# A change to a kernel

A Trainium2 kernel in Tile. Each change is traced through the code before it is run; then its result is given, and at the end why.

## The inputs

From the reference program:

~~~python
kernel_name = 'mk_adaln_d1_jaxref_r4_ba4b26'
_drawn_inputs = setup_inputs
def setup_inputs(seed: int=0):
    np.random.seed(seed)
    _w = jnp.asarray
    def _L0_attn_setup():
        import jax, jax.numpy as jnp
        import numpy as np
        NUM_HEADS = 16
        key = jax.random.key(seed)
        k1, k2, k3, k4 = jax.random.split(key, 4)
        B, N, D = (4, 512, 256)
        inputs = jax.random.normal(k1, (B, N, D), dtype=jnp.float32)
        w_in = jax.random.normal(k2, (3 * D, D), dtype=jnp.float32) * D ** (-0.5)
        w_out = jax.random.normal(k3, (D, D), dtype=jnp.float32) * D ** (-0.5)
        b_out = jax.random.normal(k4, (D,), dtype=jnp.float32) * 0.02
        return {'inputs': inputs, 'w_in': w_in, 'w_out': w_out, 'b_out': b_out}
    _L0_attn_in = _L0_attn_setup()
    def _L0_ffn_setup():
        import jax, jax.numpy as jnp
        import numpy as np
        DIM = 256
        def _reference_tuple_inner(x, W_r, W_k, W_v, mu_r, mu_k):
            B, T, C = x.shape
            x_prev = jnp.concatenate([jnp.zeros((B, 1, C), x.dtype), x[:, :-1, :]], axis=1)
            xr = mu_r * x + (1.0 - mu_r) * x_prev
            xk = mu_k * x + (1.0 - mu_k) * x_prev
            r = jax.nn.sigmoid(jnp.einsum('btc,dc->btd', xr, W_r))
            k = jnp.einsum('btc,dc->btd', xk, W_k)
            k_act = jnp.square(jax.nn.relu(k))
            out = r * jnp.einsum('btc,dc->btd', k_act, W_v)
            new_state = x[:, -1, :]
            return (out, new_state)
        key = jax.random.key(seed)
        ks = jax.random.split(key, 6)
        B, T, C = (8, 512, DIM)
        x = jax.random.normal(ks[0], (B, T, C), dtype=jnp.float32)
        s = 1.0 / np.sqrt(C)
        W_r = jax.random.uniform(ks[1], (C, C), jnp.float32, -s, s)
        W_k = jax.random.uniform(ks[2], (C, C), jnp.float32, -s, s)
        W_v = jax.random.uniform(ks[3], (C, C), jnp.float32, -s, s)
        mu_r = jax.random.uniform(ks[4], (C,), jnp.float32)
        mu_k = jax.random.uniform(ks[5], (C,), jnp.float32)
        return {'x': x, 'W_r': W_r, 'W_k': W_k, 'W_v': W_v, 'mu_r': mu_r, 'mu_k': mu_k}
    _L0_ffn_in = _L0_ffn_setup()
    _L0_c = _w((lambda *s: np.random.randn(*s).astype(np.float32) * 0.05)(8, 256))
    _L0_wmod = _w((lambda *s: np.random.randn(*s).astype(np.float32) * 0.05)(256, 6 * 256) * 256 ** (-0.5))
    _d = {'L0_attn_inputs': _L0_attn_in['inputs'], 'L0_attn_w_in': _L0_attn_in['w_in'], 'L0_attn_w_out': _L0_attn_in['w_out'], 'L0_attn_b_out': _L0_attn_in['b_out'], 'L0_ffn_W_r': _L0_ffn_in['W_r'], 'L0_ffn_W_k': _L0_ffn_in['W_k'], 'L0_ffn_W_v': _L0_ffn_in['W_v'], 'L0_ffn_mu_r': _L0_ffn_in['mu_r'], 'L0_ffn_mu_k': _L0_ffn_in['mu_k'], 'L0_c': _L0_c, 'L0_wmod': _L0_wmod}
    _x0 = _d['L0_attn_inputs']
    _d['L0_attn_inputs'] = jax.random.normal(jax.random.fold_in(jax.random.key(seed), 1), (8, 1024, 256), dtype=_x0.dtype)
    del _x0
    return _d
def setup_inputs(seed=0):
    import zlib
    import numpy as np
    out = dict(_drawn_inputs(seed))
    spreads = {}
    factors = {'L0_attn_b_out': 25.454,
     'L0_ffn_W_r': 8.0,
     'L0_ffn_W_k': 3.02,
     'L0_ffn_W_v': 2.769,
     'L0_ffn_mu_r': 8.0,
     'L0_ffn_mu_k': 5.006}
    for name, (base, spread) in spreads.items():
        noise = np.random.default_rng([zlib.crc32(name.encode()), seed]).standard_normal(out[name].shape)
        drawn = base * np.exp(spread * noise) if base else spread * noise
        out[name] = jnp.asarray(drawn.astype(out[name].dtype))
    for name, factor in factors.items():
        out[name] = (out[name] * factor).astype(out[name].dtype)
    return out
~~~

## The kernel

This version passes the check below.

~~~python
from contextlib import ExitStack
import concourse.bass as bass
import concourse.tile as tile
from concourse import mybir
from concourse.masks import make_identity
from concourse._compat import with_exitstack
F32 = mybir.dt.float32
AF = mybir.ActivationFunctionType
ALU = mybir.AluOpType
AX = mybir.AxisListType
PSUM = bass.MemoryType.PSUM
P = 128
B, N, D = 8, 1024, 256
H, HD = 16, 16
DC = D // P
CW = 512
NC = N // CW
NT = CW // P
HG = 4
NG = H // HG
ST = 32
SP = 8
EPS = 1e-5
SCALE = HD**-0.5
MASKED = -1e30
LOWEST = -3e38
VW = H * (HD + 1) + ST - HD - 1
KEPT = 2 * NG
STEPS = (
    [(0, i, True) for i in range(NT)]
    + [(1, i, False) for i in range(NT)]
    + [(1, i, True) for i in range(NT)]
)
@with_exitstack
def adaln_block(
    ctx: ExitStack,
    tc: tile.TileContext,
    x: bass.AP,
    wqk: bass.AP,
    wv: bass.AP,
    wo: bass.AP,
    b_out: bass.AP,
    w_r: bass.AP,
    w_k: bass.AP,
    w_v: bass.AP,
    mu_r: bass.AP,
    mu_k: bass.AP,
    cT: bass.AP,
    wmod: bass.AP,
    out: bass.AP,
):
    nc = tc.nc
    const = ctx.enter_context(tc.tile_pool(name="const", bufs=1))
    sb = ctx.enter_context(tc.tile_pool(name="sb", bufs=1))
    dram = ctx.enter_context(tc.tile_pool(name="dram", bufs=1, space=bass.MemoryType.DRAM))
    ps_t = ctx.enter_context(tc.tile_pool(name="ps_t", bufs=3, space=PSUM))
    ps_s = ctx.enter_context(tc.tile_pool(name="ps_s", bufs=3, space=PSUM))
    ps_o = ctx.enter_context(tc.tile_pool(name="ps_o", bufs=1, space=PSUM))
    ps_f = ctx.enter_context(tc.tile_pool(name="ps_f", bufs=1, space=PSUM))
    def bank(name):
        return ps_f.tile([P, CW], F32, tag="f", name=name)
    A = {(b, c): {} for b in range(B) for c in range(NC)}
    G = [dict() for _ in range(B)]
    U = [dict() for _ in range(B * NG)]
    def tokens(ap, b, c):
        return ap[b, c * CW : (c + 1) * CW, :].rearrange("(t p) d -> p t d", p=P)
    def load_xa(b, c):
        A[b, c]["xa"] = sb.tile([P, NT, D], F32, tag="xa", name=f"xa{b}_{c}")
        nc.sync.dma_start(A[b, c]["xa"], tokens(x, b, c))
    load_xa(0, 0)
    def load(ap, cols, name):
        t = const.tile([P, DC, cols], F32, tag=name, name=name)
        nc.sync.dma_start(t, ap.rearrange("(c p) e -> p c e", p=P))
        return t
    scT = load(cT, B, "scT")
    wqk_sb = const.tile([P, DC, 2 * D], F32, tag="wqk_sb", name="wqk_sb")
    for c in range(DC):
        padded = sb.tile([P, 2 * H, ST], F32, tag="h", bufs=2, name=f"padded{c}")
        nc.sync.dma_start(
            padded, wqk[c * P : (c + 1) * P, :].rearrange("p (h e) -> p h e", e=ST)
        )
        nc.vector.tensor_copy(
            wqk_sb[:, c, :].rearrange("p (h e) -> p h e", e=HD), padded[:, :, :HD]
        )
    wv_sb = load(wv, D, "wv_sb")
    wgate = const.tile([P, DC, 2, D], F32, tag="wgate", name="wgate")
    for n, k in enumerate((2, 5)):
        nc.sync.dma_start(
            wgate[:, :, n, :],
            wmod[:, k * D : (k + 1) * D].rearrange("(c p) e -> p c e", p=P),
        )
    wo_sb = load(wo, D, "wo_sb")
    wr_sb = load(w_r, D, "wr_sb")
    wk_sb = load(w_k, D, "wk_sb")
    wfv_sb = load(w_v, D, "wfv_sb")
    mus = const.tile([P, 2, DC], F32, tag="mus", name="mus")
    for n, mu in enumerate((mu_r, mu_k)):
        nc.sync.dma_start(mus[:, n, :], mu.rearrange("(c p) -> p c", p=P))
    b_bc = const.tile([P, D], F32, tag="b_bc", name="b_bc")
    nc.sync.dma_start(b_bc, b_out.partition_broadcast(P))
    ident = const.tile([P, P], F32, tag="ident", name="ident")
    make_identity(nc, ident)
    mask = const.tile([P, CW], F32, tag="mask", name="mask")
    nc.gpsimd.memset(mask, 0.0)
    nc.gpsimd.affine_select(
        out=mask[:, CW - P :],
        in_=mask[:, CW - P :],
        pattern=[[-1, P]],
        compare_op=ALU.is_ge,
        fill=MASKED,
        base=0,
        channel_multiplier=1,
    )
    m_half = const.tile([P, NT], F32, tag="m_half", name="m_half")
    nc.gpsimd.memset(m_half, -0.5)
    q_of, k_of = [], []
    for u in range(KEPT):
        q_of.append(const.tile([P, N], F32, tag=f"q{u}", name=f"q{u}"))
        k_of.append(const.tile([P, N], F32, tag=f"k{u}", name=f"k{u}"))
        (nc.vector if u % 2 else nc.gpsimd).memset(k_of[u], 1.0)
        (nc.gpsimd if u % 2 else nc.vector).memset(q_of[u], 0.0)
    zeros = const.tile([HG, P], F32, tag="zeros", name="zeros")
    nc.gpsimd.memset(zeros, 0.0)
    v_of = []
    for n in range(2 * NC):
        v_of.append(const.tile([P, NT, VW], F32, tag=f"v{n}", name=f"v{n}"))
        (nc.vector if n % 2 else nc.gpsimd).memset(
            v_of[n].rearrange("p t e -> p (t e)"), 1.0
        )
    def row_of(t):
        return t.rearrange("(j s) n -> j s n", s=ST)[:, HD, :]
    def v_tile(b, i):
        return v_of[(b * NC + i // NT) % (2 * NC)][:, i % NT]
    modT = const.tile([P, 4, DC, B], F32, tag="modT", name="modT")
    sg = const.tile([P, DC, B], F32, tag="sg", name="sg")
    nc.scalar.activation(sg, scT, AF.Tanh, scale=0.5)
    nc.vector.tensor_scalar(sg, sg, 1.0, 0.5, ALU.add, ALU.mult)
    nc.vector.tensor_mul(scT, scT, sg)
    pm = bank("pm")
    for n, k in enumerate((0, 1, 3, 4)):
        wm = sb.tile([P, DC, D], F32, tag="h", bufs=2, name=f"wm{n}")
        nc.sync.dma_start(
            wm, wmod[:, k * D : (k + 1) * D].rearrange("(c p) e -> p c e", p=P)
        )
        for f in range(DC):
            at = (n * DC + f) * B
            for c in range(DC):
                nc.tensor.matmul(
                    pm[:, at : at + B],
                    wm[:, c, f * P : (f + 1) * P],
                    scT[:, c, :],
                    start=(c == 0),
                    stop=(c == DC - 1),
                )
    nc.vector.tensor_copy(modT.rearrange("p k f b -> p (k f b)"), pm[:, : 4 * DC * B])
    for n in (1, 3):
        nc.vector.tensor_scalar_add(modT[:, n], modT[:, n], 1.0)
    SHIFT_A, SCALE_A, SHIFT_B, SCALE_B = range(4)
    def gates(b):
        scb = sb.tile([P, DC, P], F32, tag="over", bufs=2, name=f"scb{b}")
        nc.gpsimd.tensor_copy(scb, scT[:, :, b : b + 1].to_broadcast([P, DC, P]))
        pg = bank(f"pg{b}")
        for c in range(DC):
            nc.tensor.matmul(
                pg,
                scb[:, c, :],
                wgate[:, c].rearrange("p n e -> p (n e)"),
                start=(c == 0),
                stop=(c == DC - 1),
            )
        both = sb.tile([P, 2, 2 * D], F32, tag="h", bufs=2, name=f"gates{b}")
        sign, gate = both[:, 0, :], both[:, 1, :]
        nc.vector.tensor_scalar(sign, pg, 0.0, 2.0, ALU.is_ge, ALU.mult)
        nc.scalar.activation(gate, pg, AF.Abs)
        nc.gpsimd.tensor_scalar_max(gate, gate, 0.25)
        nc.vector.scalar_tensor_tensor(gate, sign, -1.0, gate, ALU.add, ALU.mult)
        nc.vector.tensor_scalar_mul(gate[:, D:], gate[:, D:], 0.5)
        G[b]["wo"] = sb.tile([P, DC, D], F32, tag="wob", bufs=2, name=f"wob{b}")
        G[b]["wv"] = sb.tile([P, DC, D], F32, tag="wvb", bufs=2, name=f"wvb{b}")
        G[b]["bias"] = sb.tile([P, D], F32, tag="biasb", bufs=2, name=f"biasb{b}")
        for n, (to, of) in enumerate(((G[b]["wo"], wo_sb), (G[b]["wv"], wfv_sb))):
            for c in range(DC):
                nc.gpsimd.tensor_mul(
                    to[:, c, :], of[:, c, :], gate[:, n * D : (n + 1) * D]
                )
        nc.gpsimd.tensor_mul(G[b]["bias"], b_bc, gate[:, :D])
    def halves(f):
        return [lambda: f(0), lambda: f(1)]
    def statistics(xt, S, tag, half):
        if half == 0:
            S["st"] = sb.tile([P, NT, 6], F32, tag="st", bufs=2, name=f"st{tag}")
            S["mv"] = sb.tile([P, NT, 2], F32, tag="mv", bufs=2, name=f"mv{tag}")
            S["rs"] = sb.tile([P, NT], F32, tag="rs", bufs=2, name=f"rs{tag}")
        st, mv, rs = S["st"], S["mv"], S["rs"]
        for t in (2 * half, 2 * half + 1):
            nc.vector.bn_stats(st[:, t, :], xt[:, t, :])
            nc.vector.bn_aggr(mv[:, t, :], st[:, t, :])
        if half:
            nc.vector.tensor_scalar_add(rs, mv[:, :, 1], EPS)
            nc.gpsimd.tensor_tensor(rs, rs, m_half, ALU.pow)
    def normalise(xt, S, tag, half):
        if half == 0:
            S["h"] = sb.tile([P, NT, D], F32, tag="h", bufs=2, name=f"h{tag}")
        for t in (2 * half, 2 * half + 1):
            nc.vector.tensor_scalar(
                S["h"][:, t, :],
                xt[:, t, :],
                S["mv"][:, t, 0:1],
                S["rs"][:, t : t + 1],
                ALU.subtract,
                ALU.mult,
            )
    def transposed(h, to, b, d, shift, scale, name):
        pt = bank(name)
        for t in range(NT):
            nc.tensor.transpose(
                pt[:, t * P : (t + 1) * P], h[:, t, d * P : (d + 1) * P], ident
            )
        nc.scalar.activation(
            to,
            pt,
            AF.Identity,
            bias=modT[:, shift, d, b : b + 1],
            scale=modT[:, scale, d, b : b + 1],
        )
    def rows(to, lhs, rhs, ts):
        for n, t in enumerate(ts):
            for d in range(DC):
                nc.tensor.matmul(
                    to[:, n * D : (n + 1) * D],
                    lhs[:, d, t * P : (t + 1) * P],
                    rhs[:, d, :],
                    start=(d == 0),
                    stop=(d == DC - 1),
                )
    def prep(b, c):
        S = A[b, c]
        def stats(half):
            statistics(S["xa"], S, f"a{b}_{c}", half)
        def norm(half):
            normalise(S["xa"], S, f"a{b}_{c}", half)
            if half == 0:
                return
            nxt = b * NC + c + 1
            if nxt < B * NC:
                load_xa(nxt // NC, nxt % NC)
        def turn(d):
            if d == 0:
                S["hT"] = sb.tile([P, DC, CW], F32, tag="hT", name=f"hT{b}_{c}")
            transposed(S["h"], S["hT"][:, d, :], b, d, SHIFT_A, SCALE_A, f"pta{b}_{c}_{d}")
        def qk(n, half):
            pq = bank(f"pq{b}_{c}_{n}_{half}")
            at = n * D + half * P
            for d in range(DC):
                nc.tensor.matmul(
                    pq,
                    wqk_sb[:, d, at : at + P],
                    S["hT"][:, d, :],
                    start=(d == 0),
                    stop=(d == DC - 1),
                )
            w = sb.tile([P, CW], F32, tag="qk", bufs=2, name=f"qk{b}_{c}_{n}_{half}")
            if n == 0:
                nc.scalar.mul(w, pq, SCALE)
            else:
                nc.scalar.copy(w, pq)
            for g2 in range(2):
                to = (q_of, k_of)[n][(b * NG + 2 * half + g2) % KEPT]
                if n == 0:
                    nc.sync.dma_start(
                        row_of(to)[:, c * CW : (c + 1) * CW].rearrange(
                            "j (t q) -> j t q", q=P
                        ),
                        zeros.unsqueeze(1).to_broadcast([HG, NT, P]),
                    )
                for j in range(HG):
                    nc.sync.dma_start(
                        to[j * ST : j * ST + HD, c * CW : (c + 1) * CW],
                        w[(g2 * HG + j) * HD : (g2 * HG + j + 1) * HD, :],
                    )
        def v(t0):
            pv = bank(f"pv{b}_{c}_{t0}")
            rows(pv, S["hT"], wv_sb, (t0, t0 + 1))
            to = v_of[(b * NC + c) % (2 * NC)]
            nc.scalar.copy(
                to[:, t0 : t0 + 2, : H * (HD + 1)].rearrange(
                    "p t (h e) -> p t h e", e=HD + 1
                )[:, :, :, :HD],
                pv.rearrange("p (t h e) -> p t h e", t=2, e=HD),
            )
        return [
            *halves(stats),
            *halves(norm),
            lambda: turn(0),
            lambda: turn(1),
            *[lambda n=n, half=half: qk(n, half) for half in range(2) for n in range(2)],
            lambda: v(0),
            lambda: v(2),
        ]
    def maxima(u, k, half):
        c, i, diagonal = STEPS[k]
        V = U[u]
        q, kk = q_of[u % KEPT], k_of[u % KEPT]
        t = NT - 1 - i if diagonal else i
        n = (t + 1) * P if diagonal else CW
        k0 = c * CW if diagonal else 0
        q0 = c * CW + t * P
        if ("max", c) not in V:
            V["max", c] = sb.tile([P, HG * NT], F32, tag="max", bufs=3, name=f"max{u}_{c}")
        mx = V["max", c]
        js = (2 * half, 2 * half + 1)
        pp = [ps_s.tile([P, CW], F32, tag="s", name=f"pp{u}_{k}_{j}") for j in js]
        def products():
            for n2, j in enumerate(js):
                rs = slice(j * ST, (j + 1) * ST)
                nc.tensor.matmul(
                    pp[n2][:, :n],
                    q[rs, q0 : q0 + P],
                    kk[rs, k0 : k0 + n],
                    start=True,
                    stop=True,
                )
        def largest():
            for n2, j in enumerate(js):
                to = mx[:, t * HG + j : t * HG + j + 1]
                if not diagonal:
                    nc.vector.tensor_reduce(to, pp[n2], AX.X, ALU.max)
                    continue
                nc.vector.tensor_tensor_reduce(
                    out=pp[n2][:, :n],
                    in0=pp[n2][:, :n],
                    in1=mask[:, CW - n :],
                    scale=1.0,
                    scalar=to if c else LOWEST,
                    op0=ALU.add,
                    op1=ALU.max,
                    accum_out=to,
                )
        return products, largest
    def subtract(u, c):
        V = U[u]
        pt = bank(f"pmx{u}_{c}")
        for t in range(NT):
            nc.tensor.transpose(
                pt[:HG, t * P : (t + 1) * P], V["max", c][:, t * HG : (t + 1) * HG], ident
            )
        row = sb.tile([HG, CW], F32, tag="mrow", name=f"mrow{u}_{c}")
        nc.scalar.mul(row, pt[:HG, :], -1.0)
        nc.sync.dma_start(row_of(q_of[u % KEPT])[:, c * CW : (c + 1) * CW], row)
    def weights(u, k, half):
        c, i, diagonal = STEPS[k]
        V = U[u]
        q, kk = q_of[u % KEPT], k_of[u % KEPT]
        lo = i * P if diagonal else 0
        k0 = (c * NT + i) * P if diagonal else i * P
        js = (2 * half, 2 * half + 1)
        pw = [ps_t.tile([P, CW], F32, tag="t", name=f"pw{u}_{k}_{j}") for j in js]
        def products():
            for n2, j in enumerate(js):
                rs = slice(j * ST, (j + 1) * ST)
                nc.tensor.matmul(
                    pw[n2][:, lo:],
                    kk[rs, k0 : k0 + P],
                    q[rs, c * CW + lo : (c + 1) * CW],
                    start=True,
                    stop=True,
                )
        def exponentials():
            w = sb.tile([P, 2, CW], F32, tag="w", bufs=4, name=f"w{u}_{k}_{half}")
            for n2 in range(2):
                nc.scalar.activation(w[:, n2, lo:], pw[n2][:, lo:], AF.Exp)
            if diagonal:
                nc.gpsimd.affine_select(
                    out=w[:, :, lo : lo + P],
                    in_=w[:, :, lo : lo + P],
                    pattern=[[0, 2], [1, P]],
                    compare_op=ALU.is_ge,
                    fill=0.0,
                    base=0,
                    channel_multiplier=-1,
                )
            V["w", k, half] = w
        return products, exponentials
    def attend(u, k):
        c, i, diagonal = STEPS[k]
        V = U[u]
        b, g = divmod(u, NG)
        lo = i * P if diagonal else 0
        kt = c * NT + i if diagonal else i
        first, last = kt == 0, kt == (c + 1) * NT - 1
        if first:
            V["po", c] = ps_o.tile([P, CW], F32, tag="o", name=f"po{u}_{c}")
        for half in range(2):
            w = V.pop(("w", k, half))
            for n2 in range(2):
                j = 2 * half + n2
                nc.tensor.matmul(
                    V["po", c][j * ST : (j + 1) * ST, lo:],
                    v_tile(b, kt)[:, (g * HG + j) * (HD + 1) :][:, :ST],
                    w[:, n2, lo:],
                    start=first,
                    stop=last,
                )
        if last:
            V["o", c] = sb.tile([P, CW], F32, tag="o", bufs=3, name=f"o{u}_{c}")
            nc.scalar.copy(V["o", c], V["po", c])
    def gather(u, c):
        V = U[u]
        b, g = divmod(u, NG)
        S = A[b, c]
        if g == 0:
            S["oT"] = sb.tile([P, DC, CW], F32, tag=f"oT{c}", bufs=2, name=f"oT{b}_{c}")
        if g % 2 == 0:
            S["sums"] = dram.tile([2 * HG, CW], F32, tag="sums", bufs=4, name=f"sums{u}_{c}")
        nc.sync.dma_start(
            S["sums"][(g % 2) * HG : (g % 2 + 1) * HG, :], row_of(V["o", c])
        )
        for j in range(HG):
            at = (g % 2) * HG * HD + j * HD
            nc.sync.dma_start(
                S["oT"][at : at + HD, g // 2, :], V["o", c][j * ST : j * ST + HD, :]
            )
    def spread_sums(b, c, d):
        S = A[b, c]
        S["few", d] = sb.tile([2 * HG * SP, CW // SP], F32, tag="few", bufs=2, name=f"few{b}_{c}_{d}")
        nc.sync.dma_start(S["few", d], S["sums"].rearrange("h (s q) -> (h s) q", s=SP))
    def invert(b, c, d):
        S = A[b, c]
        few = S["few", d]
        nc.vector.reciprocal(few, few)
        over = dram.tile([2 * HG, CW], F32, tag="over", bufs=4, name=f"over{b}_{c}_{d}")
        nc.sync.dma_start(over.rearrange("h (s q) -> (h s) q", s=SP), few)
        S["over", d] = sb.tile([P, CW], F32, tag="over", bufs=2, name=f"ov{b}_{c}_{d}")
        for h in range(2 * HG):
            nc.sync.dma_start(
                S["over", d][h * HD : (h + 1) * HD, :],
                over[h, :].partition_broadcast(HD),
            )
    def divide(b, c, d):
        S = A[b, c]
        nc.gpsimd.tensor_mul(S["oT"][:, d, :], S["oT"][:, d, :], S["over", d])
    def post(b, c):
        S = A[b, c]
        before = {}
        def load_xb():
            S["x"] = sb.tile([P, NT, D], F32, tag="xb", bufs=2, name=f"xb{b}_{c}")
            nc.sync.dma_start(S["x"], tokens(x, b, c))
        def bias():
            for t in range(NT):
                nc.gpsimd.tensor_add(S["x"][:, t, :], S["x"][:, t, :], G[b]["bias"])
        def flat(t0):
            return S["x"][:, t0 : t0 + 2, :].rearrange("p t e -> p (t e)")
        def project(t0):
            py = bank(f"py{b}_{c}_{t0}")
            rows(py, S["oT"], G[b]["wo"], (t0, t0 + 1))
            nc.vector.tensor_add(flat(t0), flat(t0), py)
        def stats(half):
            statistics(S["x"], S, f"b{b}_{c}", half)
        def norm(half):
            normalise(S["x"], S, f"b{b}_{c}", half)
        def turn(d):
            if d == 0:
                S["h2T"] = sb.tile([P, DC, CW + 1], F32, tag="h2T", name=f"h2T{b}_{c}")
                if c == 0:
                    nc.gpsimd.memset(S["h2T"][:, :, 0:1], 0.0)
                else:
                    nc.gpsimd.tensor_copy(S["h2T"][:, :, 0:1], A[b, 0]["edge"])
            to = S["h2T"][:, d, 1:]
            transposed(S["h"], to, b, d, SHIFT_B, SCALE_B, f"ptb{b}_{c}_{d}")
        def mix():
            if c == 0:
                S["edge"] = sb.tile([P, DC, 1], F32, tag="edge", name=f"edge{b}")
                nc.gpsimd.tensor_copy(S["edge"], S["h2T"][:, :, CW:])
            S["step"] = sb.tile([P, DC, CW], F32, tag="step", name=f"step{b}_{c}")
            S["mix"] = sb.tile([P, DC, CW], F32, tag="mix", name=f"mix{b}_{c}")
            for d in range(DC):
                nc.gpsimd.tensor_sub(
                    S["step"][:, d, :], S["h2T"][:, d, 1:], S["h2T"][:, d, :CW]
                )
        def mixed(n):
            for d in range(DC):
                nc.vector.scalar_tensor_tensor(
                    (S["mix"], S["step"])[n][:, d, :],
                    S["step"][:, d, :],
                    mus[:, n, d : d + 1],
                    S["h2T"][:, d, :CW],
                    ALU.mult,
                    ALU.add,
                )
        def receptance(t0):
            pr = bank(f"pr{b}_{c}_{t0}")
            rows(pr, S["mix"], wr_sb, (t0, t0 + 1))
            r = sb.tile([P, CW], F32, tag="r", bufs=2, name=f"r{b}_{c}_{t0}")
            nc.scalar.activation(r, pr, AF.Tanh, scale=0.5)
            S["r", t0] = r
        def key(e):
            pk = bank(f"pk{b}_{c}_{e}")
            for d in range(DC):
                nc.tensor.matmul(
                    pk,
                    wk_sb[:, d, e * P : (e + 1) * P],
                    S["step"][:, d, :],
                    start=(d == 0),
                    stop=(d == DC - 1),
                )
            if e == 0:
                S["ka"] = sb.tile([P, DC, CW], F32, tag="mix", name=f"ka{b}_{c}")
            ka = S["ka"][:, e, :]
            nc.scalar.activation(ka, pk, AF.Relu)
            nc.gpsimd.tensor_mul(ka, ka, ka)
        def value(t0):
            pv = bank(f"pkv{b}_{c}_{t0}")
            rows(pv, S["ka"], G[b]["wv"], (t0, t0 + 1))
            r = S["r", t0]
            nc.vector.scalar_tensor_tensor(r, r, 1.0, pv, ALU.add, ALU.mult)
            nc.gpsimd.tensor_add(flat(t0), flat(t0), r)
            if t0:
                nc.sync.dma_start(tokens(out, b, c), S["x"])
        def both(*fs):
            def f():
                for g in fs:
                    g()
            return f
        return [
            load_xb,
            *([lambda: gates(b)] if c == 0 else []),
            bias,
            lambda: project(0),
            both(lambda: project(2), lambda: stats(0)),
            lambda: stats(1),
            *halves(norm),
            lambda: turn(0),
            lambda: turn(1),
            mix,
            lambda: mixed(0),
            both(lambda: receptance(0), lambda: mixed(1)),
            lambda: receptance(2),
            lambda: key(0),
            lambda: key(1),
            lambda: value(0),
            lambda: value(2),
        ]
    soon = []
    def step(uT, uS, k, now, fill):
        for half in range(2):
            pT = weights(uT, k, half) if uT is not None else None
            pS = maxima(uS, k, 1 - half) if uS is not None else None
            for p in (pT, pS):
                if p:
                    p[0]()
            for p in (pT, pS):
                if p:
                    p[1]()
            if half == 0:
                while soon and soon[0][0] <= now:
                    soon.pop(0)[1]()
                for f in fill:
                    f()
        done = (uT, k - 1) if k else (uT - 1 if uT else -1, len(STEPS) - 1)
        if uT is not None and done[0] >= 0:
            attend(*done)
            c, i, diagonal = STEPS[done[1]]
            if diagonal and i == NT - 1:
                soon.append((now + 1, lambda: gather(done[0], c)))
                b, g = divmod(done[0], NG)
                if g % 2:
                    soon.append((now + 2, lambda: spread_sums(b, c, g // 2)))
                    soon.append((now + 4, lambda: invert(b, c, g // 2)))
                    soon.append((now + 6, lambda: divide(b, c, g // 2)))
        if uS is not None and k in (NT - 1, len(STEPS) - 1):
            soon.append((now + 1, lambda: subtract(uS, 0 if k == NT - 1 else 1)))
        soon.sort(key=lambda z: z[0])
    def spread(lists):
        slots = [[] for _ in range(NG * len(STEPS))]
        for items, over in lists:
            for n, f in enumerate(items):
                slots[n * over // len(items)].append(f)
        return slots
    n_units = B * NG
    now = 0
    for f in prep(0, 0) + prep(0, 1):
        f()
    for k in range(len(STEPS)):
        step(None, 0, k, now, [])
        now += 1
    for b in range(B):
        before = prep(b + 1, 0) + prep(b + 1, 1) if b + 1 < B else []
        after = post(b - 1, 0) + post(b - 1, 1) if b else []
        n_fill = NG * len(STEPS)
        slots = spread([(after, n_fill - 1), (before, n_fill - len(STEPS) - 1)])
        for g in range(NG):
            u = b * NG + g
            for k in range(len(STEPS)):
                step(u, u + 1 if u + 1 < n_units else None, k, now, slots[g * len(STEPS) + k])
                now += 1
    attend(n_units - 1, len(STEPS) - 1)
    for _, f in soon:
        f()
    gather(n_units - 1, 1)
    spread_sums(B - 1, 1, 1)
    invert(B - 1, 1, 1)
    divide(B - 1, 1, 1)
    for f in post(B - 1, 0) + post(B - 1, 1):
        f()
def kernel(
    L0_attn_inputs,
    L0_attn_w_in,
    L0_attn_w_out,
    L0_attn_b_out,
    L0_ffn_W_r,
    L0_ffn_W_k,
    L0_ffn_W_v,
    L0_ffn_mu_r,
    L0_ffn_mu_k,
    L0_c,
    L0_wmod,
):
    import numpy as np
    import concourse.bacc as bacc
    from concourse.bass_utils import run_bass_kernel_spmd
    w_in = np.asarray(L0_attn_w_in)
    qk = np.zeros((2, H, ST, D), w_in.dtype)
    qk[:, :, :HD] = w_in[: 2 * D].reshape(2, H, HD, D)
    given = {
        "x": L0_attn_inputs,
        "wqk": qk.reshape(2 * H * ST, D).T,
        "wv": w_in[2 * D :].T,
        "wo": np.asarray(L0_attn_w_out).T,
        "b_out": L0_attn_b_out,
        "w_r": np.asarray(L0_ffn_W_r).T,
        "w_k": np.asarray(L0_ffn_W_k).T,
        "w_v": np.asarray(L0_ffn_W_v).T,
        "mu_r": L0_ffn_mu_r,
        "mu_k": L0_ffn_mu_k,
        "cT": np.asarray(L0_c).T,
        "wmod": L0_wmod,
    }
    nc = bacc.Bacc("TRN2", target_bir_lowering=False, num_devices=1)
    arrays, args = {}, []
    for name, a in given.items():
        a = np.ascontiguousarray(a)
        arrays[f"in_{name}"] = a
        args.append(
            nc.dram_tensor(
                f"in_{name}", a.shape, mybir.dt.from_np(a.dtype), kind="ExternalInput"
            ).ap()
        )
    args.append(nc.dram_tensor("out_0", (B, N, D), F32, kind="ExternalOutput").ap())
    with tile.TileContext(nc) as tc:
        adaln_block(tc, *args)
    r = run_bass_kernel_spmd(nc, [arrays], core_ids=[0])
    return r.results[0]["out_0"]
~~~

## The check

Each version is built for the chip and then run in the instruction-level simulator with its race detector on. The run must end, and the outputs must be finite and agree with the reference within bounds. A version can fail by a data race, a semaphore race, a deadlock, NaN or inf, wrong values, a read of memory that it has not written, or a refusal by the build. The simulator fills memory that was never written with NaN and refuses most reads of bytes that still belong to an earlier tile. Tile gives a tile its slot at its first write; tiles of one tag take their slots in the order in which the code first writes them, while other ready work may be reordered; a deadlock over slots is found when the kernel is built.

## Change 1, to the kernel above

~~~diff
--- before.py
+++ after.py
@@ -25,6 +25,7 @@
 MASKED = -1e30
 LOWEST = -3e38
 VW = H * (HD + 1) + ST - HD - 1
+LAG = 10
 KEPT = 2 * NG
 STEPS = (
     [(0, i, True) for i in range(NT)]
@@ -73,15 +74,26 @@
         nc.sync.dma_start(t, ap.rearrange("(c p) e -> p c e", p=P))
         return t
     scT = load(cT, B, "scT")
+    wm = []
+    for n, k in enumerate((0, 1, 3, 4)):
+        wm.append(sb.tile([P, DC, D], F32, tag="w", bufs=4, name=f"wm{n}"))
+        if n < 2:
+            nc.sync.dma_start(
+                wm[n], wmod[:, k * D : (k + 1) * D].rearrange("(c p) e -> p c e", p=P)
+            )
+    padded = []
+    for c in range(DC):
+        padded.append(
+            sb.tile([P, 2 * H, ST], F32, tag=("step", "mix")[c], name=f"padded{c}")
+        )
+        nc.sync.dma_start(
+            padded[c], wqk[c * P : (c + 1) * P, :].rearrange("p (h e) -> p h e", e=ST)
+        )
+    for n, k in ((2, 3), (3, 4)):
+        nc.sync.dma_start(
+            wm[n], wmod[:, k * D : (k + 1) * D].rearrange("(c p) e -> p c e", p=P)
+        )
     wqk_sb = const.tile([P, DC, 2 * D], F32, tag="wqk_sb", name="wqk_sb")
-    for c in range(DC):
-        padded = sb.tile([P, 2 * H, ST], F32, tag="h", bufs=2, name=f"padded{c}")
-        nc.sync.dma_start(
-            padded, wqk[c * P : (c + 1) * P, :].rearrange("p (h e) -> p h e", e=ST)
-        )
-        nc.vector.tensor_copy(
-            wqk_sb[:, c, :].rearrange("p (h e) -> p h e", e=HD), padded[:, :, :HD]
-        )
     wv_sb = load(wv, D, "wv_sb")
     wgate = const.tile([P, DC, 2, D], F32, tag="wgate", name="wgate")
     for n, k in enumerate((2, 5)):
@@ -100,33 +112,23 @@
     nc.sync.dma_start(b_bc, b_out.partition_broadcast(P))
     ident = const.tile([P, P], F32, tag="ident", name="ident")
     make_identity(nc, ident)
-    mask = const.tile([P, CW], F32, tag="mask", name="mask")
-    nc.gpsimd.memset(mask, 0.0)
-    nc.gpsimd.affine_select(
-        out=mask[:, CW - P :],
-        in_=mask[:, CW - P :],
-        pattern=[[-1, P]],
-        compare_op=ALU.is_ge,
-        fill=MASKED,
-        base=0,
-        channel_multiplier=1,
-    )
     m_half = const.tile([P, NT], F32, tag="m_half", name="m_half")
     nc.gpsimd.memset(m_half, -0.5)
     q_of, k_of = [], []
     for u in range(KEPT):
         q_of.append(const.tile([P, N], F32, tag=f"q{u}", name=f"q{u}"))
         k_of.append(const.tile([P, N], F32, tag=f"k{u}", name=f"k{u}"))
-        (nc.vector if u % 2 else nc.gpsimd).memset(k_of[u], 1.0)
-        (nc.gpsimd if u % 2 else nc.vector).memset(q_of[u], 0.0)
+    def clear_strips(us):
+        for u in us:
+            (nc.gpsimd if u % 2 else nc.vector).memset(q_of[u], 0.0)
+            (nc.gpsimd if u % 2 else nc.vector).memset(k_of[u], 1.0)
     zeros = const.tile([HG, P], F32, tag="zeros", name="zeros")
-    nc.gpsimd.memset(zeros, 0.0)
     v_of = []
     for n in range(2 * NC):
         v_of.append(const.tile([P, NT, VW], F32, tag=f"v{n}", name=f"v{n}"))
-        (nc.vector if n % 2 else nc.gpsimd).memset(
-            v_of[n].rearrange("p t e -> p (t e)"), 1.0
-        )
+    def clear_v(ns):
+        for n in ns:
+            nc.gpsimd.memset(v_of[n].rearrange("p t e -> p (t e)"), 1.0)
     def row_of(t):
         return t.rearrange("(j s) n -> j s n", s=ST)[:, HD, :]
     def v_tile(b, i):
@@ -136,25 +138,23 @@
     nc.scalar.activation(sg, scT, AF.Tanh, scale=0.5)
     nc.vector.tensor_scalar(sg, sg, 1.0, 0.5, ALU.add, ALU.mult)
     nc.vector.tensor_mul(scT, scT, sg)
-    pm = bank("pm")
-    for n, k in enumerate((0, 1, 3, 4)):
-        wm = sb.tile([P, DC, D], F32, tag="h", bufs=2, name=f"wm{n}")
-        nc.sync.dma_start(
-            wm, wmod[:, k * D : (k + 1) * D].rearrange("(c p) e -> p c e", p=P)
-        )
-        for f in range(DC):
-            at = (n * DC + f) * B
-            for c in range(DC):
-                nc.tensor.matmul(
-                    pm[:, at : at + B],
-                    wm[:, c, f * P : (f + 1) * P],
-                    scT[:, c, :],
-                    start=(c == 0),
-                    stop=(c == DC - 1),
-                )
-    nc.vector.tensor_copy(modT.rearrange("p k f b -> p (k f b)"), pm[:, : 4 * DC * B])
-    for n in (1, 3):
-        nc.vector.tensor_scalar_add(modT[:, n], modT[:, n], 1.0)
+    def modulation(n0):
+        pm = bank(f"pm{n0}")
+        for n in (n0, n0 + 1):
+            for f in range(DC):
+                at = ((n - n0) * DC + f) * B
+                for c in range(DC):
+                    nc.tensor.matmul(
+                        pm[:, at : at + B],
+                        wm[n][:, c, f * P : (f + 1) * P],
+                        scT[:, c, :],
+                        start=(c == 0),
+                        stop=(c == DC - 1),
+                    )
+        nc.vector.tensor_copy(
+            modT[:, n0 : n0 + 2].rearrange("p k f b -> p (k f b)"), pm[:, : 2 * DC * B]
+        )
+        nc.vector.tensor_scalar_add(modT[:, n0 + 1], modT[:, n0 + 1], 1.0)
     SHIFT_A, SCALE_A, SHIFT_B, SCALE_B = range(4)
     def gates(b):
         scb = sb.tile([P, DC, P], F32, tag="over", bufs=2, name=f"scb{b}")
@@ -541,10 +541,10 @@
             lambda: value(2),
         ]
     soon = []
-    def step(uT, uS, k, now, fill):
+    def step(T, T1, S, now, fill):
         for half in range(2):
-            pT = weights(uT, k, half) if uT is not None else None
-            pS = maxima(uS, k, 1 - half) if uS is not None else None
+            pT = weights(*T, half) if T else None
+            pS = maxima(*S, 1 - half) if S else None
             for p in (pT, pS):
                 if p:
                     p[0]()
@@ -556,51 +556,90 @@
                     soon.pop(0)[1]()
                 for f in fill:
                     f()
-        done = (uT, k - 1) if k else (uT - 1 if uT else -1, len(STEPS) - 1)
-        if uT is not None and done[0] >= 0:
-            attend(*done)
-            c, i, diagonal = STEPS[done[1]]
+        if T1:
+            attend(*T1)
+            c, i, diagonal = STEPS[T1[1]]
             if diagonal and i == NT - 1:
-                soon.append((now + 1, lambda: gather(done[0], c)))
-                b, g = divmod(done[0], NG)
+                soon.append((now + 1, lambda: gather(T1[0], c)))
+                b, g = divmod(T1[0], NG)
                 if g % 2:
                     soon.append((now + 2, lambda: spread_sums(b, c, g // 2)))
                     soon.append((now + 4, lambda: invert(b, c, g // 2)))
                     soon.append((now + 6, lambda: divide(b, c, g // 2)))
-        if uS is not None and k in (NT - 1, len(STEPS) - 1):
-            soon.append((now + 1, lambda: subtract(uS, 0 if k == NT - 1 else 1)))
+        if S and S[1] in (NT - 1, len(STEPS) - 1):
+            soon.append((now + 1, lambda: subtract(S[0], STEPS[S[1]][0])))
         soon.sort(key=lambda z: z[0])
-    def spread(lists):
-        slots = [[] for _ in range(NG * len(STEPS))]
-        for items, over in lists:
-            for n, f in enumerate(items):
-                slots[n * over // len(items)].append(f)
-        return slots
-    n_units = B * NG
-    now = 0
-    for f in prep(0, 0) + prep(0, 1):
+    n_fill = NG * len(STEPS)
+    order = []
+    for b in range(B):
+        gs = range(b * NG, (b + 1) * NG)
+        if b < B - 1:
+            order += [(u, k) for u in gs for k in range(len(STEPS))]
+        else:
+            order += [(u, k) for u in gs for k in range(NT)]
+            order += [(u, k) for u in gs for k in range(NT, len(STEPS))]
+    slots = [[] for _ in range(len(order) + LAG)]
+    def fill(items, first, last):
+        for n, f in enumerate(items):
+            slots[first + n * (last - first) // len(items)].append(f)
+    first = prep(0, 0)
+    second = prep(0, 1)
+    fill(second[:8], 0, 4)
+    fill(first[8:] + second[8:], 4, LAG)
+    fill([lambda: modulation(2)], 2, 3)
+    for b in range(B):
+        at = LAG + b * n_fill
+        if 0 < b:
+            n = n_fill - 1 if b < B - 1 else 5 * n_fill // 8
+            fill(post(b - 1, 0) + post(b - 1, 1), at, at + n)
+        if b < B - 1:
+            fill(prep(b + 1, 0) + prep(b + 1, 1), at, at + n_fill - LAG - 1)
+        else:
+            fill(post(b, 0), at + n_fill // 2 + 2, at + n_fill)
+    clear_strips([0, 1])
+    nc.gpsimd.memset(zeros, 0.0)
+    for f in first[:2]:
         f()
-    for k in range(len(STEPS)):
-        step(None, 0, k, now, [])
-        now += 1
-    for b in range(B):
-        before = prep(b + 1, 0) + prep(b + 1, 1) if b + 1 < B else []
-        after = post(b - 1, 0) + post(b - 1, 1) if b else []
-        n_fill = NG * len(STEPS)
-        slots = spread([(after, n_fill - 1), (before, n_fill - len(STEPS) - 1)])
-        for g in range(NG):
-            u = b * NG + g
-            for k in range(len(STEPS)):
-                step(u, u + 1 if u + 1 < n_units else None, k, now, slots[g * len(STEPS) + k])
-                now += 1
-    attend(n_units - 1, len(STEPS) - 1)
+    modulation(0)
+    for f in first[2:4]:
+        f()
+    for c in range(DC):
+        nc.scalar.copy(
+            wqk_sb[:, c, :].rearrange("p (h e) -> p h e", e=HD), padded[c][:, :, :HD]
+        )
+    for f in first[4:8]:
+        f()
+    mask = const.tile([P, CW], F32, tag="mask", name="mask")
+    nc.gpsimd.memset(mask, 0.0)
+    nc.gpsimd.affine_select(
+        out=mask[:, CW - P :],
+        in_=mask[:, CW - P :],
+        pattern=[[-1, P]],
+        compare_op=ALU.is_ge,
+        fill=MASKED,
+        base=0,
+        channel_multiplier=1,
+    )
+    clear_v([0, 1])
+    clear_strips(range(2, KEPT))
+    clear_v([2, 3])
+    for now, f in enumerate(slots):
+        step(
+            order[now - LAG] if now >= LAG else None,
+            order[now - LAG - 1] if now > LAG else None,
+            order[now] if now < len(order) else None,
+            now,
+            f,
+        )
+    now = len(slots)
+    attend(*order[-1])
     for _, f in soon:
         f()
-    gather(n_units - 1, 1)
+    gather(B * NG - 1, 1)
     spread_sums(B - 1, 1, 1)
     invert(B - 1, 1, 1)
     divide(B - 1, 1, 1)
-    for f in post(B - 1, 0) + post(B - 1, 1):
+    for f in post(B - 1, 1):
         f()
 def kernel(
     L0_attn_inputs,
~~~

### Trace

1. Hunks in order.
- `LAG = 10`: distance in slots between `maxima` and `weights`.
- `wm[0..3]` move to tag `w` (bufs=4); `padded[0]`, `padded[1]` move to tags `step`, `mix` (bufs=1); the copy into `wqk_sb` leaves.
- `mask` moves down; the memsets of `q_of`, `k_of`, `v_of`, `zeros` become `clear_strips`, `clear_v` and a later line.
- `modulation(n0)`: one bank of tag `f` per call, `modT[:, n0:n0+2]`.
- `step(T, T1, S, ...)`: explicit (unit, step) pairs.
- New `order`, 394 `slots`, `fill`, a new prologue, `post(7, 0)` inside the loop.

2. Prep list indices: 0-1 stats, 2-3 norm, 4-5 turn, 6 `qk(0,0)`, 7 `qk(1,0)`, 8 `qk(0,1)`, 9 `qk(1,1)`, 10-11 `v`. The prologue runs `first[0:8]`. `fill(second[:8], 0, 4)` places item n at slot n*4//8: stats slot 0, norm slot 1, `turn(0)`, `turn(1)` slot 2, two `qk` slot 3. `fill(first[8:] + second[8:], 4, LAG)` places item n at 4 + n*6//8: 4, 4, 5, 6, 7, 7, 8, 9. So `first[8]`, `first[9]` sit in slot 4, `first[10]` in 5, `first[11]` in 6.

3. Tag `hT` has one slot: `sb` is `bufs=1` and the line is `S["hT"] = sb.tile([P, DC, CW], F32, tag="hT", ...)`. `hT0_0` is written in the prologue. `hT0_1` is first written in slot 2 by the `nc.scalar.activation` of `transposed`. `hT0_0` is still read in slots 4 to 6 by the matmuls of `qk(0,1)`, `qk(1,1)`, `v(0)`, `v(2)`. A tile is released after all its accessors, so the activation into `hT0_1` cannot run until the matmuls of `pv0_0_2` finish. Other ready work may be reordered, so this alone is not yet a cycle. Do those matmuls need anything that comes after the activation?

4. They need a bank: `bank` is `ps_f.tile([P, CW], F32, tag="f")` and `ps_f` has `bufs=1`. First writes of tag `f` in code order: `pm0`, `pta0_0_0`, `pta0_0_1`, `pq0_0_0_0`, `pq0_0_1_0`, then slot 2 `pta0_1_0`, `pta0_1_1`, `pm2`, slot 3 `pq0_1_0_0`, `pq0_1_1_0`, slot 4 `pmx0_0`, `pq0_0_0_1`, `pq0_0_1_1`, then `pv0_0_0`, `pv0_0_2`. Tiles of one tag are first written in this order.
- `pta0_1_0` takes the bank with its four transposes; its only reader is `nc.scalar.activation(to, pt, ...)` with `to = S["hT"][:, d, :]` of `hT0_1`.
- That activation waits for the slot of `hT`, held by `hT0_0`.
- `hT0_0` is released after the matmuls into `pq0_0_0_1` through `pv0_0_2`.
- `pq0_0_0_1` must be written after `pta0_1_0` and needs the single bank, freed only by that activation.
The chain returns to its start. No reordering breaks it, since the order inside tag `f` is fixed. In the old code `prep(0, 0) + prep(0, 1)` ran all twelve items of chunk 0 before `turn` of chunk 1; this interleaving is new. The finding is a cycle over slots on every schedule.

5. Space. Tag `w` is sized by `[P, 2, CW]` = 4 KiB; `wm` is 2·256·4 = 2 KiB. `padded` is 32·32·4 = 4 KiB, equal to `step` and `mix` at 2·512·4. No tag grows and PSUM stays at 3+3+1+1 = 8 banks. A refusal for space is not raised by the change.

6. Tags `w`, `step`, `mix`. Four `wm` fill four slots; `wm[0:2]` are released by `modulation(0)`, `wm[2:4]` by `modulation(2)` in slot 2, and the first `w` tile is written in slot 10. `padded` is released by the prologue's `nc.scalar.copy`, long before the first `mix`. ScalarE may copy SBUF to SBUF in fp32. These close, apart from `pm2` standing behind `pta0_1_0` in step 4.

7. `modulation`. For n0=0, `at` = 0, 8, 16, 24, width 8, total 32 = `2 * DC * B`. Each group's two matmuls end before the next `start`; the Trainium skill, "PSUM — Partial Sum Buffer", states that a first matmul clears the bits and leaves the data, so finished columns survive. `modT[:, 1]` and `modT[:, 3]` get the +1. `turn` of prep reads indices 0, 1 after `modulation(0)`; indices 2, 3 are first read in `post`, after slot 2. Values agree with the old block.

8. Strips. `clear_strips([0, 1])` and the `zeros` memset precede `first[6]`, `first[7]`, which write strips `2*0 + g2` = 0, 1. `clear_strips(range(2, KEPT))` precedes slot 4, where strips 2, 3 are first loaded. `clear_v` precedes `v(0)` in slot 5, and `mask` precedes slot 0. `maxima(0, k)`: k=0..3 reads chunk 0 from the prologue; k=4 in slot 4 reads `q` columns 512.. written in slot 3. Unit 2 starts in slot 24, after slots 4 and 7. `attend(0, 0)` in slot 11 follows the `v` items, the last in slot 9. Every such read has its writer earlier in the code.

9. Lag. `subtract(u, 0)` is queued at 12u+3 and runs in 12u+4; `weights(u, 0)` runs in 12u+10. `subtract(u, 1)` runs in 12u+12; `weights(u, 4)` in 12u+14. For batch 7 (base 336), `subtract(31, 0)` runs in 352 against `weights` in 358, and `subtract(28, 1)` in 360 against 362. The subtraction comes first each time.

10. Batch boundary. `prep(1)` fills slots 10 + n*37//24, the last `qk` (n=21) in 42 and the last `v` in 45; `maxima(4, 0)` runs in 48. `post(0, 0)` starts at 58. `attend(3, 11)` runs in slot 58, `divide(0, 1, 1)` in 64; `project` of chunk 1 is item 21 of 35, slot 58 + 21·47//35 = 86. `divide(0, 0, 1)` ran in 56, before `project(0)` at 62. Ordered.

11. Last batch. `post(6)` spans 346 to 375, `post(7, 0)` starts at 346+24+2 = 372. `attend(31, 3)` is order index 351, slot 362, so `divide(7, 0, 1)` runs in 368. The two posts overlap in 372 to 375: `gates(7)` in 373, `value(2)` of (6,1) at 346 + 34·30//35 = 375. Tag `xb` has two slots: `xb6_0` was released at its store, `xb6_1` and `xb7_0` coexist. Tag `r` of (7,0) is written after 375. `wvb` with two slots holds batches 6 and 7. No second cycle shows here.

12. Weighing. The values, spaces and first reads traced in steps 5 to 11 close. The fault of steps 3 and 4 is certain on every schedule: `pta0_1_0` holds the one bank of tag `f` until `hT0_1` is written, `hT0_1` needs the one slot of `hT`, and `hT0_0` is held for `pq0_0_0_1`, which needs that bank. A deadlock over slots is found at the build, ahead of any simulated fault. The forecast is a deadlock reported when the kernel is built.

Verdict before the run: it deadlocks (chance of passing: 4 in 100).

### Result

The version deadlocked.

~~~text
DeadlockException: Deadlock detected!
Tile pta0_1_1_301 (needed by I-302, InstMatmult from kernel.py::216) is waiting for a slot of tag 'f' of pool 'ps_f' (bufs=1); all of that tag's slots are held by pta0_1_0_295.
Tile hT0_1_294 (needed by I-300, InstActivation from kernel.py::219) is waiting for a slot of tag 'hT' of pool 'sb' (bufs=1); all of that tag's slots are held by hT0_0_181.
Tile xa2_0_1454 (needed by I-1455, InstDMACopy from kernel.py::70) is waiting for a slot of tag 'xa' of pool 'sb' (bufs=1); all of that tag's slots are held by xa1_1_690.
Tile xb1_0_4546 (needed by I-4547, InstDMACopy from kernel.py::447) is waiting for a slot of tag 'xb' of pool 'sb' (bufs=2); all of that tag's slots are held by xb0_0_2421, xb0_1_3515.
Tile ha1_1_1384 (needed by I-1385, InstTensorScalarPtr from kernel.py::205) is waiting for a slot of tag 'h' of pool 'sb' (bufs=2); all of that tag's slots are held by ha0_1_275, ha1_0_654.
If the tiles on a line above must be live at the same time, raise bufs= for their tag or give some of them another tag.
  line 688, in kernel: with tile.TileContext(nc) as tc:
~~~

## Trying a fix

Steps 3 and 4 found it: pta0_1_0 holds the slot of tag 'f', I-300 waits to write hT0_1, and hT0_0 holds tag 'hT'. A repair can issue first[8:] before second's turns; a second hT buffer would nearly exhaust SBUF.

~~~diff
--- before.py
+++ after.py
@@ -586,5 +586,6 @@
     second = prep(0, 1)
     fill(second[:8], 0, 4)
-    fill(first[8:] + second[8:], 4, LAG)
+    fill(first[8:], 0, 2)
+    fill(second[8:], 4, LAG)
     fill([lambda: modulation(2)], 2, 3)
     for b in range(B):
~~~

The four remaining readers of hT0_0 now sit in slots 0, 0, 1 and 1, ahead of both turns in slot 2, so the bank order no longer crosses the hT order. Their strips and v tiles are cleared before the loop. The rest of second lands in slots 4, 5, 7 and 8, before unit 2 and the lagged attend need it. No tile grows. The remaining risk is a hidden fault in the last batch's new order. Chance of passing: 88 in 100.

The patched version passed the check.

The run confirms that the cycle is gone and that the lag, the memsets and the last batch, all left as in change 1, hide no second fault that the check finds; it was not made on a chip. The patch cures the fault. It gives up the spread of chunk 0's last four items over slots 4 to 6, now placed in slots 0 and 1. `bufs=2` on `hT` is another place, for 4 KiB more per partition, which no printed run tested.

## Why change 1 failed

The rule that decides the case is the check's own: tiles of one tag are first written in code order. A tile that waits for its slot therefore also holds back every later tile of its tag. The line that gives `hT` one slot also stands in the kernel before the change. There it was protected by `prep(0, 0) + prep(0, 1)`, which issued every reader of chunk 0's tile before `turn` of chunk 1. The lines on `xa`, `xb` and `h` are likely tiles stalled behind the cycle.

On a chip. The build stops while the instructions are being ordered, so no program exists and nothing reaches a chip.

The trace in hindsight. Step 4 decided it, on the slot numbers of step 2. Step 10 holds one false number: counted from 0, as `fill` counts, `project(0)` of chunk 1 is item 20, in slot 58 + 20·47//35 = 84; item 21, in slot 86, is `project(2)`. The order it claims still holds, since `divide(0, 1, 1)` runs in 64. The closing remark of step 11, "No second cycle shows here", rested on tags `xb`, `r` and `wvb` alone, without `h`, `h2T`, `mix`, `step` or `f`. The patched version keeps the overlap of the two posts in slots 372 to 375 and passes, so the remark was right. It also keeps the lines that steps 7 and 9 to 11 trace. Of step 8's placements it moves those of the last four items of chunk 0, to slots 0 and 1, and those of chunk 1's last four, of which the last is now in slot 8.

To carry over. When a change interleaves the item lists of two chunks, list each one-slot tag's last reader for the first chunk and first writer for the second. If the writer comes earlier in the code and empties the single PSUM bank that the remaining readers need, the slots form a cycle. The same cycle can form between any two tags whose slots are all held, in SBUF or PSUM, also where a tag has more than one slot.
